# A change to a kernel

A Trainium2 kernel in raw Bass. Each change is traced through the code before it is run; then its result is given, and at the end why.

## The inputs

The reference program's inputs, by name, type and shape:

~~~text
L0_attn_x: float32 [8, 512, 128]
L0_attn_params: float32 [16, 36]
L0_attn_Wv: float32 [128, 128]
L0_attn_bv: float32 [128]
L0_attn_Wo: float32 [128, 128]
L0_attn_bo: float32 [128]
L0_ffn_ln1_w: float32 [2, 128]
L0_ffn_ln1_b: float32 [2, 128]
L0_ffn_ln2_w: float32 [2, 128]
L0_ffn_ln2_b: float32 [2, 128]
L0_ffn_wq: float32 [2, 128, 128]
L0_ffn_wk: float32 [2, 128, 128]
L0_ffn_wv: float32 [2, 128, 128]
L0_ffn_wo: float32 [2, 128, 128]
L0_ffn_bq: float32 [2, 128]
L0_ffn_bk: float32 [2, 128]
L0_ffn_bv: float32 [2, 128]
L0_ffn_bo: float32 [2, 128]
L0_ffn_gate_w: float32 [2, 128, 8]
L0_ffn_gate_b: float32 [2, 8]
L0_ffn_e_w1: float32 [2, 8, 128, 512]
L0_ffn_e_b1: float32 [2, 8, 512]
L0_ffn_e_w2: float32 [2, 8, 512, 128]
L0_ffn_e_b2: float32 [2, 8, 128]
L0_c: float32 [8, 128]
L0_wmod: float32 [128, 768]
~~~

## The kernel

This version passes the check below. Parts that the changes do not touch are left out, as marked.

~~~python
from contextlib import ExitStack
import concourse.bass as bass
from concourse import mybir
F32 = mybir.dt.float32
BF16 = mybir.dt.bfloat16
U32 = mybir.dt.uint32
I32 = mybir.dt.int32
ALU = mybir.AluOpType
ACT = mybir.ActivationFunctionType
AX_X = mybir.AxisListType.X
P = 128
EPS = 1e-5
# ... lines 13 to 16 left out
        self.s, self.first_batch, self.causal, self.own_k, self.stream = s, first_batch, causal, own_k, stream
        self.wq, self.wk, self.wv, self.bq, self.bk, self.bv = wq, wk, wv, bq, bk, bv
        self.hw, self.hb, self.n = hw, hb, n
def wait(eng, sem, value):
    if isinstance(value, int) and value <= 0:
        return
    eng.wait_ge(sem, value)
def adaln_block(nc, x_in, params, Wv, bv, Wo, bo, ln1_w, ln1_b, ln2_w, ln2_b, wq, wk, wv, wo, bq, bk, bv2, bo2,
                gate_w, gate_b, e_w1, e_b1, e_w2, e_b2, c_in, wmod, out):
    NB, S, D = x_in.shape
    H = params.shape[0]
    HD = D // H
    TC = S // P
    E = gate_w.shape[2]
    FF = e_w1.shape[3]
    FC = FF // P
    L = gate_w.shape[0]
    HG = 4
    G = H // HG
    PAIRS = H // 2
    STEPS = G * TC
    UNITS = STEPS * HG
    LAG = 8
# ... lines 40 to 49 left out
    STACK_DMAS = 2
    SHIFT_DMAS = 4
    with ExitStack() as ctx:
# ... lines 53 to 59 left out
        yr = sb("yr", [P, NB * S])
# ... lines 61 to 69 left out
        NROW = 12 + 2 * E * FC + 1 + L
        rows = sb("rows", [NROW, P])
        cols = sb("cols", [P, NROW])
        cols_regrouped = sb("cols_regrouped", [P, NROW])
        LN1W, LN1B, LN2W, LN2B, BQ, BK, B1, BV = 0, 2, 4, 6, 8, 10, 12, NROW - 1 - L
        bias_row = sb("bias_row", [P, 1 + L, P])
        gate_bias = sb("gate_bias", [P, L, E])
        gate_sb = sb("gate_sb", [P, L, E])
# ... lines 78 to 85 left out
        w1_sb = sb("w1_sb", [P, E, FF])
# ... lines 87 to 93 left out
        modB = sb("modB", [P, NB, 4, P])
        stats = sb("stats", [P, TC, 6])
        mean_var = sb("mean_var", [P, TC, 2])
        var_eps = sb("var_eps", [P, TC])
        rstd = sb("rstd", [P, TC])
        xn = sb("xn", [P, TC, P])
        hT = sb("hT", [P, S])
# ... lines 101 to 104 left out
        stacks = sb("stacks", [P, 6, PAIRS, S], BF16)
        Qs = [[stacks[:, 2 * n + a] for a in range(2)] for n in range(2)]
        Ks = [stacks[:, 4 + n] for n in range(2)]
# ... lines 108 to 131 left out
        y_sb = sb("y_sb", [P, TC, P])
        yT = sb("yT", [P, S])
        bias_gated = sb("bias_gated", [P, P])
        stats2 = sb("stats2", [P, TC, 6])
        mean_var2 = sb("mean_var2", [P, TC, 2])
        var_eps2 = sb("var_eps2", [P, TC])
        rstd2 = sb("rstd2", [P, TC])
# ... lines 139 to 167 left out
        banks = [psum(f"bank{n}") for n in range(8)]
        AV = banks[5]
        MA, MB = banks[6], banks[7]
        HB = banks[0:4]
        YB = banks[4:6]
        EARLY_LOADS = 16 * (2 + HD + 9)
        LATE_LOADS = 16 * (1 + 2 * L + 6)
        DVE_SILU = 2 * len(Vt) + 2 + 3
        DVE_CONDT = DVE_SILU + 4
        DVE_MODCOL = DVE_CONDT + 4
        DVE_MODROW = DVE_MODCOL + 10
        DVE_WEIGHTS = DVE_MODROW + 4
        ACT_MODB = 3 + NB
        s_ld = sem("early_loaded")
        s_late = sem("late_loaded")
# ... lines 183 to 188 left out
        s_dve0 = sem("dve_setup_chain")
        s_pe0 = sem("pe_setup")
        s_act0 = sem("act_setup")
# ... lines 192 to 202 left out
        outer = Phase(attention_names("o", ("wo_gated", "bias_gated", "stats2_done", "tail_chain", "tail_normed",
                                                       "tail_scaled", "tail_done", "mv2_chain")), first_batch=0, causal=False, own_k=False, stream=xr,
                      wq=tril_block[:, :], wk=None, wv=w_outer[:, 0, :], bq=None, bk=None, bv=cols[:, BV:BV + 1],
                      hw=None, hb=None, n=None)
        layer_sems = attention_names("l")
        layer = [Phase(layer_sems, first_batch=n * NB, causal=True, own_k=True, stream=yr,
                       wq=wq_sb[:, n, :], wk=wk_sb[:, n, :], wv=wv_sb[:, n, :],
                       bq=cols_regrouped[:, BQ + n:BQ + n + 1], bk=cols_regrouped[:, BK + n:BK + n + 1], bv=cols[:, BV + 1 + n:BV + 2 + n],
                       hw=cols[:, LN1W + n:LN1W + n + 1], hb=cols[:, LN1B + n:LN1B + n + 1], n=n) for n in range(2)]
        tok = {n: sem(f"t_{n}") for n in (
            "stats_done", "mv_chain", "rstd_chain", "xn_ready", "xT_ready", "hT_ready", "logits_ready", "logits_copied",
            "gap_ready", "gap_exp", "gate_chain", "combine_ready", "combine_T", "combineT_copied", "b2_ready",
            "b2_added", "hidden", "gelu_done", "expert_out", "accumulated")}
# ... lines 216 to 223 left out
        def tokens(stream, b, c=None):
            if c is None:
                return stream[:, bass.ds(b * S, S)].rearrange("p (c d) -> p c d", c=TC)
            return stream[:, bass.ds(b * S + c * P, P)]
        def batches(eng, ph, body):
# ... lines 229 to 235 left out
        def second_pass(i, q, prev, cur, k, lag):
            if k < lag:
                return i - 1, 1 - q, k + STEPS - lag, prev
            return i, q, k - lag, cur
        def first_banks(ph):
            return 3
        def bank_q(ph, v):
# ... lines 243 to 248 stand in the diff
            return weigh_lag(ph) - LAG
        def first_chunk(ph, k):
            return TC - 1 - k % TC if ph.causal else k % TC
        def first_width(ph, c):
            return (c + 1) * P if ph.causal else S
        def second_low(ph, c):
            return c * P if ph.causal else 0
        block = ctx.enter_context(nc.Block())
        @block.sync
        def _(sp):
# ... lines 259 to 310 left out
            def spill_q(ph, b):
                spill(ph, b, q_parts, q_dram, Q_RUNS, ph.s["q_split"], ph.s["q_spilled"])
            def spill_k(ph, b):
                if ph.own_k:
                    spill(ph, b, k_parts, k_dram, K_RUNS, ph.s["k_split"], ph.s["k_spilled"])
                else:
                    spill(ph, b, q_parts, k_dram, K_RUNS, ph.s["q_split"], ph.s["k_spilled"])
            def stack_q(ph, b, q):
                stack(ph, b, Qs[q], q_dram, ph.s["q_spilled"], ph.s["q_stacked"])
            def stack_k(ph, b, q):
                stack(ph, b, [Ks[q]] * 2, k_dram, ph.s["k_spilled"], ph.s["k_stacked"])
            def shift_rows(ph, b, q, g):
                sp.wait_ge(ph.s["shift_copied"], b * G + g + 1)
                sp.sem_inc(s_own_sp, 1)
# ... lines 325 to 356 stand in the diff
                    n = j * NSLOT + slot
                    sp.sem_inc(s_own_sp, 1)
                    e = sp.value_load(seq_idx[0:1, bass.ds(n, 1)], min_val=0, max_val=E - 1)
                    wait(sp, seq["accumulated"], n - NSLOT + 1)
                    sp.wait_ge(seq["picked"], 1)
# ... lines 362 to 372 left out
        def _(pool):
            chain = [0]
            def link(ins):
                chain[0] += 1
                ins.then_inc(s_pool0, 1)
                pool.wait_ge(s_pool0, chain[0])
# ... lines 379 to 430 left out
            def attention(ph):
                s = ph.s
                def prep(b, piece):
                    if piece == 1:
                        wait(pool, s["xT_ready"], b)
                    normalise(piece, xn[:, :, :], tokens(ph.stream, b - ph.first_batch), mean_var, s["stats_done"],
                              s["rstd_chain"], s["xn_ready"], var_eps, rstd, b)
# ... lines 438 to 450 left out
                def gate_wo(b):
                    wait(pool, s["out_proj"], b)
                    pool.tensor_tensor(wo_gated[:, :].unsqueeze(1), w_outer[:, 1, :].unsqueeze(1),
                                       modB[:, bass.ds(b, 1), 0, :], ALU.mult).then_inc(s["wo_gated"], 1)
                def tail(b):
# ... lines 456 to 463 left out
                    pool.tensor_tensor(t, t, modB[:, bass.ds(b, 1), 1, :].to_broadcast([P, TC, P]), ALU.add)\
                        .then_inc(s["tail_done"], 1)
                def split_q(b, piece):
                    split(piece, q_f, q_parts, s["qf_ready"], s["q_copied"], s["q_split_chain"], s["q_split"], b)
                def split_k(b, piece):
                    split(piece, k_f, k_parts, s["kf_ready"], s["k_copied"], s["k_split_chain"], s["k_split"], b)
                def mask(b, step):
                    wait(pool, s["exp_done"], b * UNITS + (step + 1) * HG)
# ... lines 472 to 515 stand in the diff
            tok_prep(0)
            tok_gap(0)
# ... lines 518 to 525 stand in the diff
            wait(pool, seq["rstd_chain"], 1)
            pool.tensor_tensor(rstd_all[:, :], ve_all[:, :], minus_half[:, :], ALU.pow).then_inc(seq["rstd_ready"], 1)
            wait(pool, seq["gap_ready"], 1)
            pool.tensor_tensor(gap_exp[0:NB, 0:1], e_const[0:NB, 0:1], gap[0:NB, 0:1], ALU.pow).then_inc(seq["gap_exp"], 1)
            def finish(b):
                wait(pool, seq["accumulated"], b * 2 + 2)
# ... lines 532 to 545 left out
        def _(act):
# ... lines 547 to 551 left out
            def attention(ph):
# ... lines 553 to 571 left out
                def copy_q(b):
                    done = [(s["q_stacked"], 16 * STACK_DMAS)] + ([] if ph.own_k else [(s["k_stacked"], 16 * STACK_DMAS)])
                    copy_proj(b, MA, q_f, q_parts, ph.bq, s["q_proj"], s["qf_ready"], s["q_copied"], s["q_split"], done)
                def copy_k(b):
                    copy_proj(b, MB, k_f, k_parts, ph.bk, s["k_proj"], s["kf_ready"], s["k_copied"], s["k_split"],
                              [(s["k_stacked"], 16 * STACK_DMAS)])
                def exp(b, step, n):
                    u = step * HG + n
                    act.wait_ge(s["scores_k"], b * UNITS + u + 1)
                    wait(act, s["av_done"], b * STEPS + step + 1 - (TC if ph.causal else 2))
                    w = S - second_low(ph, step % TC)
                    act.activation(probs(ph, step)[:, n, :], bank_k(ph, u)[:, 0:w], ACT.Exp, scale=SCALE).then_inc(s["exp_done"], 1)
                def copy_av(b, g):
                    act.wait_ge(s["av_done"], b * STEPS + TC * (g + 1))
                    wait(act, s["heads_sel"], b * G + g - 1)
                    act.activation(av_sb[g % 2][:, :], AV[:, :], ACT.Copy).then_inc(s["av_copied"], 1)
                def copy_v(b, q):
                    act.wait_ge(s["v_proj"], b + 1)
                    wait(act, s["av_done"], (b - 1) * STEPS)
                    act.activation(Vt[q][:, :, :, 0:HD].rearrange("p c h d -> p (c h) d"),
                                   MA[:, :].rearrange("p (n d) -> p n d", d=HD), ACT.Copy).then_inc(s["v_ready"], 1)
# ... lines 593 to 642 stand in the diff
                        if f == 0:
                            wait(act, tok["expert_out"], b * E + e - 1)
                        act.activation(hid[e % 2][:, f, :], HB[f][:, :], ACT.Gelu,
                                       bias=cols[:, B1 + u:B1 + u + 1]).then_inc(tok["gelu_done"], 1)
            tok_hT(0)
            tok_experts(0)
            tok_hT(1)
# ... lines 650 to 658 stand in the diff
                act.activation(hT_all[:, b * S:(b + 1) * S], (MA, MB)[b % 2][:, :], ACT.Identity, bias=cols[:, LN2B + 1:LN2B + 2],
                               scale=cols[:, LN2W + 1:LN2W + 2], accum_out=hsum[:, b:b + 1]).then_inc(seq["hT_ready"], 1)
            def seq_experts(j):
                for slot in range(NSLOT):
# ... lines 663 to 665 left out
                    for f in range(FC):
                        act.wait_ge(seq["hidden"], n * FC + f + 1)
                        act.activation(hid[slot % 2][:, f, :], HB[f][:, :], ACT.Gelu,
                                       bias=b1_slot[slot][:, f:f + 1]).then_inc(seq["gelu_done"], 1)
# ... lines 670 to 673 left out
        def _(dve):
            chain = [0]
            def link(ins):
                chain[0] += 1
                ins.then_inc(s_dve0, 1)
                dve.wait_ge(s_dve0, chain[0])
# ... lines 680 to 742 left out
            def attention(ph):
                s = ph.s
                def stats_of(b):
                    if ph is outer:
                        dve.wait_ge(s_x, 16 * (NB - 1))
                    wait(dve, s["xn_ready"], b)
                    statistics(ph.stream, b - ph.first_batch, stats, mean_var, s["mv_chain"], s["stats_done"], b)
# ... lines 750 to 773 left out
                def copy_shift(b, g):
                    dve.wait_ge(s["max_T"], b * G + g + 1)
                    wait(dve, rows_shifted(ph, g), (b * (G // 2) + g // 2) * (16 * SHIFT_DMAS))
                    dve.tensor_copy(shift[g % 2][:, :], MA[:, :].bitcast(BF16)[0:2 * HG, 0:S]).then_inc(s["shift_copied"], 1)
                def normalise_heads(b, g):
# ... lines 779 to 784 left out
                    dve.tensor_tensor(y_sb[:, :, 32 * g:32 * g + 32].rearrange("p c (h d) -> p c h d", d=HD),
                                      m[:, :, 0:32].rearrange("p c (h d) -> p c h d", d=HD),
                                      recip[:, :, :].unsqueeze(3).to_broadcast([P, TC, HG, HD]), ALU.mult)\
                        .then_inc(s["y_ready"], 1)
                def residual(b):
                    dve.wait_ge(s["out_proj"], b + 1)
                    dve.wait_ge(s["bias_added"], b + 1)
                    t = tokens(ph.stream, b - ph.first_batch)
                    dve.tensor_tensor(t, MA[:, :].rearrange("p (c d) -> p c d", c=TC), t, ALU.add)\
                        .then_inc(s["residual_done"], 1)
                def tail_stats(b):
# ... lines 796 to 831 stand in the diff
                for c in range(nc_):
                    dve.max(t8[0:rows_, c, :], lg[0:rows_, c, :]).then_inc(s_chain, 1)
                settled(s_chain, n0 + nc_)
                for c in range(nc_):
# ... lines 836 to 842 stand in the diff
                lg = logits[:, :, :]
                dve.tensor_tensor(lg, MB[:, 0:TC * E].rearrange("p (c e) -> p c e", c=TC),
# ... lines 845 to 849 left out
            def tok_gate_b(b):
                s_, n = tok["gate_chain"], [b * GC + 2 * TC]
                def step(ins):
# ... lines 853 to 874 left out
                dve.tensor_copy(combineT[:, :], MA[0:E, :]).then_inc(tok["combineT_copied"], 1)
# ... lines 876 to 879 left out
                dve.tensor_tensor(t, MB[:, :].rearrange("p (c d) -> p c d", c=TC), t, ALU.add).then_inc(tok["b2_added"], 1)
            def tok_accumulate(b, e):
                dve.wait_ge(tok["expert_out"], b * E + e + 1)
                if e > 0:
                    dve.wait_ge(tok["accumulated"], b * E + e)
                if e == 3:
                    dve.wait_ge(tok["b2_added"], b + 1)
                for c in range(TC):
                    t = tokens(yr, b, c)
# ... lines 889 to 895 stand in the diff
                tok_combineT(i)
                for e in range(1, E):
                    tok_accumulate(i, e - 1)
                    if e == 1 and nxt:
# ... lines 900 to 905 stand in the diff
            tok_gate_a(0)
# ... lines 907 to 916 stand in the diff
            dve.wait_ge(seq["mv_chain"], NB * TC)
# ... lines 918 to 920 left out
            for b in range(NB):
                wait(dve, seq["xT_ready"], b - 1)
                for c in range(TC):
                    n = b * TC + c
                    ins = dve.tensor_scalar(seq_xn[b % 2][:, c, :], yr[:, n * P:(n + 1) * P], mv_all[:, n, 0:1],
# ... lines 926 to 974 left out
        def _(pe):
# ... lines 976 to 987 left out
            for m in range(2):
                ins = pe.matmul(MA[:, 384 + m * NB:384 + (m + 1) * NB], wmod_sb[:, m * P:(m + 1) * P], condT[:, :],
# ... lines 990 to 992 left out
            def spread_modulation():
                pe.wait_ge(s_dve0, DVE_MODROW)
                for b in range(NB):
                    if b >= 4:
                        pe.wait_ge(s_act0, ACT_MODB - NB + b - 3)
                    pe.matmul(banks[1 + b % 4][:, :], batch_row[:, b, :], mod_row[:, :, :].rearrange("b a d -> b (a d)"),
                              start=True, stop=True).then_inc(s_pe0, 1)
                pe.wait_ge(s_act0, ACT_MODB)
                pe.wait_ge(s_dve0, DVE_WEIGHTS)
                pe.wait_ge(s_late, LATE_LOADS)
            def transposed(bank, src, chunks=TC, rows_=P):
# ... lines 1004 to 1014 stand in the diff
                    for c in range(TC):
                        ins = pe.transpose(MA[:, :].bitcast(BF16)[0:2 * HG, c * P:(c + 1) * P],
                                           shift_tok[g % 2][:, c, :, :].rearrange("p a h -> p (a h)"), identb[:, :])
                    ins.then_inc(s["max_T"], 1)
                    freed["A"] = (s["shift_copied"], b * G + g + 1)
                def normed_T(b):
                    take("B")
                    pe.wait_ge(s["xn_ready"], b + 1)
                    transposed(MB, xn).then_inc(s["xT_ready"], 1)
                    freed["B"] = (s["hT_ready"], b + 1)
                def project_q(b):
                    take("A")
                    pe.wait_ge(s["hT_ready"], b + 1)
                    pe.matmul(MA[:, :], ph.wq, hT[:, :], start=True, stop=True).then_inc(s["q_proj"], 1)
                    freed["A"] = (s["q_copied"], b + 1)
                def project_k(b):
                    take("B")
                    pe.wait_ge(s["hT_ready"], b + 1)
                    pe.matmul(MB[:, :], ph.wk, hT[:, :], start=True, stop=True).then_inc(s["k_proj"], 1)
                    freed["B"] = (s["k_copied"], b + 1)
                def project_v(b):
# ... lines 1036 to 1049 left out
                def heads_T(b):
                    take("B")
                    pe.wait_ge(s["y_ready"], b * G + G)
                    transposed(MB, y_sb).then_inc(s["yT_done"], 1)
                    freed["B"] = (s["yT_copied"], b + 1)
# ... lines 1055 to 1076 left out
                def second(b, q, step, n):
# ... lines 1078 to 1085 left out
                def weigh(b, q, step):
# ... lines 1087 to 1089 left out
                    if ph.causal:
                        pe.wait_ge(s["masked"], b * STEPS + step + 1)
                    if step == 0:
                        pe.wait_ge(s["v_ready"], b + 1)
                    if c == 0:
                        wait(pe, s["av_copied"], b * G + g)
                    for n in range(HG):
# ... lines 1097 to 1164 stand in the diff
                for f in range(FC):
                    wait(pe, sems["gelu_done"], n * FC + f - FC + 1)
                    pe.matmul(HB[f][:, :], w1[:, f * P:(f + 1) * P], x, start=True, stop=True).then_inc(sems["hidden"], 1)
            def expert_down(sems, n, par, w2):
                pe.wait_ge(sems["gelu_done"], n * FC + FC)
                wait(pe, sems["accumulated"], n - 1)
                for c in range(TC):
                    for f in range(FC):
# ... lines 1173 to 1183 stand in the diff
                    if e == 2:
                        pe.wait_ge(tok["combineT_copied"], i + 1)
                        pe.wait_ge(tok["logits_copied"], i + 1)
                        for c in range(TC):
                            ins = pe.matmul(MB[:, c * P:(c + 1) * P], combineT[:, c * P:(c + 1) * P], b2_sb[:, :],
                                            start=True, stop=True)
# ... lines 1190 to 1195 stand in the diff
                        expert_down(tok, i * E - 1, (E - 1) % 2, w2_sb[:, E - 1, :, :])
                if nxt:
                    tok_logits(i + 1)
            tok_normed_T(0)
            tok_logits(0)
# ... lines 1201 to 1210 stand in the diff
                wait(pe, seq["hT_ready"], b - 1)
                transposed((MA, MB)[b % 2], seq_xn[b % 2]).then_inc(seq["xT_ready"], 1)
            pe.wait_ge(seq["hT_ready"], NB)
            pe.matmul(MA[0:NB, 0:E], hsum[:, :], gate_sb[:, 1, :], start=True, stop=True).then_inc(seq["logits_ready"], 1)
            pe.wait_ge(seq["both_ready"], 2)
            pe.matmul(MB[:, 0:4 * NB], ones8[:, :], seq_both[:, :, :, :].rearrange("p m b k -> p (m b k)"),
# ... lines 1217 to 1251 left out
~~~

## The check

Each version is built for the chip and then run in the instruction-level simulator with its race detector on. The run must end, and the outputs must be finite and agree with the reference within bounds. A version can fail by a data race, a semaphore race, a deadlock, NaN or inf, wrong values, a read of memory that it has not written, or a refusal by the build. The simulator fills memory that was never written with NaN and refuses most reads of bytes that still belong to an earlier tile.

## Change 1, to the kernel above

~~~diff
--- before.py
+++ after.py
@@ -243,6 +243,10 @@
             return banks[v % first_banks(ph)]
         def bank_k(ph, u):
             return banks[first_banks(ph) + u % (5 - first_banks(ph))]
+        def handed_over(eng, ph, b, *counts):
+            if ph is layer[0] and isinstance(b, int) and b == 0:
+                for name, count in counts:
+                    eng.wait_ge(outer.s[name], count)
         def weigh_lag(ph):
             return LAG + 2 if ph.causal else LAG + 1
         def select_step(ph):
@@ -325,32 +329,47 @@
                 for n in range(HG):
                     sp.dma_start(Qs[q][n % 2][SHIFT_ROW:SHIFT_ROW + 2, 2 * g + n // 2, :], shift[g % 2][n::HG, :]).then_inc(rows_shifted(ph, g), 16)
             def attention(ph):
-                n = ph.first_batch
-                spill_q(ph, n)
-                spill_k(ph, n)
-                stack_q(ph, n, 0)
-                stack_k(ph, n, 0)
-                def body(i, q, prev, cur, nxt):
-                    if prev:
-                        shift_rows(ph, i - 1, 1 - q, 3)
-                    if cur:
-                        shift_rows(ph, i, q, 0)
-                    if nxt:
-                        spill_q(ph, i + 1)
-                    if cur:
-                        shift_rows(ph, i, q, 1)
-                    if nxt:
-                        spill_k(ph, i + 1)
-                    if nxt:
-                        stack_q(ph, i + 1, 1 - q)
-                    if cur:
-                        shift_rows(ph, i, q, 2)
-                    if nxt:
-                        stack_k(ph, i + 1, 1 - q)
-                batches(sp, ph, body)
-            attention(outer)
-            attention(layer[0])
-            attention(layer[1])
+                def ready(piece, b, q):
+                    if piece == "spill_q":
+                        spill_q(ph, b)
+                    if piece == "spill_k":
+                        spill_k(ph, b)
+                    if piece == "stack_q":
+                        handed_over(sp, ph, b, ("scores_k", (NB - 1) * UNITS))
+                        stack_q(ph, b, q)
+                    if piece == "stack_k":
+                        stack_k(ph, b, q)
+                def run(follow=None):
+                    def next_ready(piece, i, q, cur, nxt):
+                        if nxt:
+                            ready(piece, i + 1, 1 - q)
+                        elif cur and follow:
+                            follow(piece)
+                    def body(i, q, prev, cur, nxt):
+                        if prev:
+                            shift_rows(ph, i - 1, 1 - q, 3)
+                        if cur:
+                            shift_rows(ph, i, q, 0)
+                        next_ready("spill_q", i, q, cur, nxt)
+                        if cur:
+                            shift_rows(ph, i, q, 1)
+                        next_ready("spill_k", i, q, cur, nxt)
+                        next_ready("stack_q", i, q, cur, nxt)
+                        if cur:
+                            shift_rows(ph, i, q, 2)
+                        next_ready("stack_k", i, q, cur, nxt)
+                    batches(sp, ph, body)
+                return ready, run
+            ready_outer, run_outer = attention(outer)
+            ready0, run0 = attention(layer[0])
+            ready1, run1 = attention(layer[1])
+            for piece in ("spill_q", "spill_k", "stack_q", "stack_k"):
+                ready_outer(piece, 0, 0)
+            run_outer(lambda piece: ready0(piece, 0, 0))
+            run0()
+            for piece in ("spill_q", "spill_k", "stack_q", "stack_k"):
+                ready1(piece, NB, 0)
+            run1()
             sp.wait_ge(seq["picked"], 1)
             def fill_slots(j):
                 for slot in range(NSLOT):
@@ -472,44 +491,59 @@
                     block_ = probs(ph, step)[:, :, 0:P]
                     pool.affine_select(out=block_, in_=block_, compare_op=ALU.is_ge, fill=0.0, base=0,
                                        pattern=[[0, HG], [1, P]], channel_multiplier=-1).then_inc(s["masked"], 1)
-                for piece in range(3):
-                    prep(ph.first_batch, piece)
-                for piece in range(3):
-                    split_q(ph.first_batch, piece)
-                for piece in range(3 if ph.own_k else 0):
-                    split_k(ph.first_batch, piece)
-                if ph is outer:
-                    link(pool.memset(stacks[:, 2:4], 0.0))
-                    link(pool.memset(Ks[1][:], 1.0))
-                    pool.wait_ge(s_act0, ACT_MODB)
-                    pool.wait_ge(s_late, LATE_LOADS)
-                def body(i, q, prev, cur, nxt):
-                    for k in range(STEPS):
-                        b, _, step, on = second_pass(i, q, prev, cur, k, LAG)
-                        if on and ph.causal:
-                            mask(b, step)
-                        if k < 3 and nxt:
-                            prep(i + 1, k)
-                        if k == 3 and cur:
-                            bias(i, q)
-                        if 5 <= k < 8 and nxt:
-                            split_q(i + 1, k - 5)
-                        if 8 <= k < 11 and nxt and ph.own_k:
-                            split_k(i + 1, k - 8)
-                    if prev and ph is outer:
-                        tail(i - 1)
-                    if cur and ph is outer:
-                        gate_wo(i)
-                batches(pool, ph, body)
-            attention(outer)
+                def ready(piece, b, q):
+                    what, n = piece
+                    if what == "xn":
+                        handed_over(pool, ph, b, ("xT_ready", NB))
+                        prep(b, n)
+                    if what == "q":
+                        split_q(b, n)
+                    if what == "k" and ph.own_k:
+                        split_k(b, n)
+                def run(follow=None):
+                    def next_ready(piece, i, q, cur, nxt):
+                        if nxt:
+                            ready(piece, i + 1, 1 - q)
+                        elif cur and follow:
+                            follow(piece)
+                    def body(i, q, prev, cur, nxt):
+                        for k in range(STEPS):
+                            b, _, step, on = second_pass(i, q, prev, cur, k, LAG)
+                            if on and ph.causal:
+                                mask(b, step)
+                            if k < 3:
+                                next_ready(("xn", k), i, q, cur, nxt)
+                            if k == 3 and cur:
+                                bias(i, q)
+                            if 5 <= k < 8:
+                                next_ready(("q", k - 5), i, q, cur, nxt)
+                            if 8 <= k < 11:
+                                next_ready(("k", k - 8), i, q, cur, nxt)
+                        if prev and ph is outer:
+                            tail(i - 1)
+                        if cur and ph is outer:
+                            gate_wo(i)
+                    batches(pool, ph, body)
+                return ready, run
+            READY = [(what, n) for what in ("xn", "q", "k") for n in range(3)]
+            ready_outer, run_outer = attention(outer)
+            ready0, run0 = attention(layer[0])
+            ready1, run1 = attention(layer[1])
+            for piece in READY:
+                ready_outer(piece, 0, 0)
+            link(pool.memset(stacks[:, 2:4], 0.0))
+            link(pool.memset(Ks[1][:], 1.0))
+            pool.wait_ge(s_act0, ACT_MODB)
+            pool.wait_ge(s_late, LATE_LOADS)
+            run_outer(lambda piece: ready0(piece, 0, 0))
             wait(pool, outer.s["residual_done"], NB)
-            attention(layer[0])
+            run0()
             wait(pool, layer[0].s["residual_done"], NB)
             def tok_prep(b):
                 wait(pool, tok["xT_ready"], b)
                 for piece in range(3):
-                    normalise(piece, xn[:, :, :], tokens(yr, b), mean_var, tok["stats_done"], tok["rstd_chain"],
-                              tok["xn_ready"], var_eps, rstd, b)
+                    normalise(piece, y_sb[:, :, :], tokens(yr, b), mean_var2, tok["stats_done"], tok["rstd_chain"],
+                              tok["xn_ready"], var_eps2, rstd2, b)
             def tok_gap(b):
                 wait(pool, tok["gap_ready"], b + 1)
                 pool.tensor_tensor(gap_exp[:, :], e_const[:, :], gap[:, :], ALU.pow).then_inc(tok["gap_exp"], 1)
@@ -518,8 +552,10 @@
             with pool.Fori(0, NB - 1) as i:
                 tok_prep(i + 1)
                 tok_gap(i + 1)
+            for piece in READY:
+                ready1(piece, NB, 0)
             wait(pool, tok["accumulated"], NB * E)
-            attention(layer[1])
+            run1()
             wait(pool, layer[1].s["residual_done"], 2 * NB)
             wait(pool, seq["aggregated"], NB * TC)
             pool.tensor_scalar(ve_all[:, :], mv_all[:, :, 1], EPS, None, ALU.add).then_inc(seq["rstd_chain"], 1)
@@ -593,50 +629,76 @@
                 def copy_yT(b):
                     act.wait_ge(s["yT_done"], b + 1)
                     act.activation(yT[:, :], MB[:, :], ACT.Identity, bias=ph.bv).then_inc(s["yT_copied"], 1)
-                if ph is outer:
-                    act.wait_ge(s_dve0, DVE_MODCOL)
-                copy_hT(ph.first_batch)
-                copy_q(ph.first_batch)
-                if ph.own_k:
-                    copy_k(ph.first_batch)
-                copy_v(ph.first_batch, 0)
-                if ph is outer:
-                    for b in range(NB):
-                        act.wait_ge(s_pe0, 8 + b)
-                        act.activation(modB[:, b, :, :].rearrange("p a d -> p (a d)"), banks[1 + b % 4][:, :], ACT.Copy)\
-                            .then_inc(s_act0, 1)
                 sel = select_step(ph)
-                def body(i, q, prev, cur, nxt):
-                    for k in range(STEPS):
-                        b, _, step, on = second_pass(i, q, prev, cur, k, LAG)
-                        if on:
-                            for n in range(HG):
-                                exp(b, step, n)
-                        b, _, step, on = second_pass(i, q, prev, cur, k, weigh_lag(ph))
-                        if on and step % TC == TC - 1:
-                            copy_av(b, step // TC)
-                        if k == 3 and nxt:
-                            copy_hT(i + 1)
-                        if k == 4 and nxt:
-                            copy_q(i + 1)
-                        if k == 5 and nxt and ph.own_k:
-                            copy_k(i + 1)
-                        if k == weigh_lag(ph) and nxt:
-                            copy_v(i + 1, 1 - q)
-                        if k == LAG + sel + 1 and prev:
-                            copy_yT(i - 1)
-                batches(act, ph, body)
-            attention(outer)
+                def ready(piece, b, q):
+                    if piece == "hT":
+                        handed_over(act, ph, b, ("v_proj", NB))
+                        copy_hT(b)
+                    if piece == "q":
+                        handed_over(act, ph, b, ("q_split", NB), ("q_stacked", NB * 16 * STACK_DMAS),
+                                    ("k_stacked", NB * 16 * STACK_DMAS))
+                        copy_q(b)
+                    if piece == "k" and ph.own_k:
+                        copy_k(b)
+                    if piece == "v":
+                        handed_over(act, ph, b, ("av_done", (NB - 1) * STEPS))
+                        copy_v(b, q)
+                def run(follow=None):
+                    def next_ready(piece, i, q, cur, nxt):
+                        if nxt:
+                            ready(piece, i + 1, 1 - q)
+                        elif cur and follow:
+                            follow(piece)
+                    def body(i, q, prev, cur, nxt):
+                        for k in range(STEPS):
+                            b, _, step, on = second_pass(i, q, prev, cur, k, LAG)
+                            if on:
+                                for n in range(HG):
+                                    exp(b, step, n)
+                            b, _, step, on = second_pass(i, q, prev, cur, k, weigh_lag(ph))
+                            if on and step % TC == TC - 1:
+                                copy_av(b, step // TC)
+                            if k == 3:
+                                next_ready("hT", i, q, cur, nxt)
+                            if k == 4:
+                                next_ready("q", i, q, cur, nxt)
+                            if k == 5:
+                                next_ready("k", i, q, cur, nxt)
+                            if k == weigh_lag(ph):
+                                next_ready("v", i, q, cur, nxt)
+                            if k == LAG + sel + 1 and prev:
+                                copy_yT(i - 1)
+                    batches(act, ph, body)
+                return ready, run
+            READY = ("hT", "q", "k", "v")
+            ready_outer, run_outer = attention(outer)
+            ready0, run0 = attention(layer[0])
+            ready1, run1 = attention(layer[1])
+            act.wait_ge(s_dve0, DVE_MODCOL)
+            for piece in READY:
+                ready_outer(piece, 0, 0)
+            for b in range(NB):
+                act.wait_ge(s_pe0, 8 + b)
+                act.activation(modB[:, b, :, :].rearrange("p a d -> p (a d)"), banks[1 + b % 4][:, :], ACT.Copy)\
+                    .then_inc(s_act0, 1)
+            run_outer(lambda piece: ready0(piece, 0, 0))
             act.wait_ge(outer.s["residual_done"], NB)
-            attention(layer[0])
+            run0()
             act.wait_ge(layer[0].s["residual_done"], NB)
             def tok_hT(b):
                 act.wait_ge(tok["xT_ready"], b + 1)
                 wait(act, tok["hidden"], b * E * FC)
-                act.activation(hT[:, :], MA[:, :], ACT.Identity, bias=cols[:, LN2B:LN2B + 1],
+                act.activation(yT[:, :], MA[:, :], ACT.Identity, bias=cols[:, LN2B:LN2B + 1],
                                scale=cols[:, LN2W:LN2W + 1]).then_inc(tok["hT_ready"], 1)
-            def tok_experts(b):
+            def tok_experts(b, follow=None):
                 for e in range(E):
+                    if follow and e == 5:
+                        follow("hT")
+                    if follow and e == 6:
+                        follow("q")
+                        follow("k")
+                    if follow and e == 7:
+                        follow("v")
                     for f in range(FC):
                         u = e * FC + f
                         act.wait_ge(tok["hidden"], b * (E * FC) + u + 1)
@@ -650,9 +712,9 @@
             with act.Fori(1, NB - 1) as i:
                 tok_experts(i)
                 tok_hT(i + 1)
-            tok_experts(NB - 1)
+            tok_experts(NB - 1, lambda piece: ready1(piece, NB, 0))
             act.wait_ge(tok["accumulated"], NB * E)
-            attention(layer[1])
+            run1()
             act.wait_ge(layer[1].s["residual_done"], 2 * NB)
             for b in range(NB):
                 act.wait_ge(seq["xT_ready"], b + 1)
@@ -796,36 +858,47 @@
                     dve.wait_ge(s["residual_done"], b + 1)
                     wait(dve, s["tail_done"], b + 1)
                     statistics(xr, b, stats2, mean_var2, s["mv2_chain"], s["stats2_done"], b)
-                if ph is not outer:
-                    stats_of(ph.first_batch)
                 sel = select_step(ph)
-                def body(i, q, prev, cur, nxt):
-                    for k in range(STEPS):
-                        if k == 0 and prev:
-                            split_max(i - 1, G - 1)
-                        elif k and k % TC == 0 and cur:
-                            split_max(i, k // TC - 1)
-                        for n in range(HG):
-                            if cur:
-                                maxima(i, k, n)
-                            if n == 1 and k == 0 and prev:
-                                copy_shift(i - 1, G - 1)
-                            elif n == 1 and k and k % TC == 0 and cur:
-                                copy_shift(i, k // TC - 1)
-                        if k == 0 and nxt:
-                            stats_of(i + 1)
-                        if prev and k % TC == sel and k <= sel + 2 * TC:
-                            normalise_heads(i - 1, k // TC + 1)
-                        if k == LAG + sel + 2 and prev:
-                            residual(i - 1)
-                        if k == LAG + sel + 3 and prev and ph is outer:
-                            tail_stats(i - 1)
-                        if k == sel + LAG + TC and cur:
-                            normalise_heads(i, 0)
-                batches(dve, ph, body)
-            attention(outer)
+                def ready(piece, b, q):
+                    handed_over(dve, ph, b, ("xn_ready", NB), ("tail_done", 2))
+                    stats_of(b)
+                def run(follow=None):
+                    def next_ready(piece, i, q, cur, nxt):
+                        if nxt:
+                            ready(piece, i + 1, 1 - q)
+                        elif cur and follow:
+                            follow(piece)
+                    def body(i, q, prev, cur, nxt):
+                        for k in range(STEPS):
+                            if k == 0 and prev:
+                                split_max(i - 1, G - 1)
+                            elif k and k % TC == 0 and cur:
+                                split_max(i, k // TC - 1)
+                            for n in range(HG):
+                                if cur:
+                                    maxima(i, k, n)
+                                if n == 1 and k == 0 and prev:
+                                    copy_shift(i - 1, G - 1)
+                                elif n == 1 and k and k % TC == 0 and cur:
+                                    copy_shift(i, k // TC - 1)
+                            if k == 0:
+                                next_ready("stats", i, q, cur, nxt)
+                            if prev and k % TC == sel and k <= sel + 2 * TC:
+                                normalise_heads(i - 1, k // TC + 1)
+                            if k == LAG + sel + 2 and prev:
+                                residual(i - 1)
+                            if k == LAG + sel + 3 and prev and ph is outer:
+                                tail_stats(i - 1)
+                            if k == sel + LAG + TC and cur:
+                                normalise_heads(i, 0)
+                    batches(dve, ph, body)
+                return ready, run
+            _, run_outer = attention(outer)
+            ready0, run0 = attention(layer[0])
+            ready1, run1 = attention(layer[1])
+            run_outer(lambda piece: ready0(piece, 0, 0))
             dve.wait_ge(outer.s["tail_done"], NB + 1)
-            attention(layer[0])
+            run0()
             dve.wait_ge(layer[0].s["residual_done"], NB)
             def top_two(lg, t8, ti, tif, gp, s_chain, n0, rows_, nc_):
                 dve.sem_inc(s_own_dve, 1)
@@ -836,7 +909,7 @@
                     dve.max_index(ti[0:rows_, c, :], t8[0:rows_, c, :], lg[0:rows_, c, :]).then_inc(s_chain, 1)
             def tok_stats(b):
                 wait(dve, tok["xn_ready"], b)
-                statistics(yr, b, stats, mean_var, tok["mv_chain"], tok["stats_done"], b)
+                statistics(yr, b, stats2, mean_var2, tok["mv_chain"], tok["stats_done"], b)
             GC = 2 * TC + 8
             def tok_gate_a(b):
                 dve.wait_ge(tok["logits_ready"], b + 1)
@@ -889,7 +962,7 @@
                     ins = dve.scalar_tensor_tensor(t, YB[e % 2][:, c * P:(c + 1) * P], combine[:, c, e:e + 1], t,
                                                    ALU.mult, ALU.add)
                 ins.then_inc(tok["accumulated"], 1)
-            def tok_body(i, prev, nxt):
+            def tok_body(i, prev, nxt, follow=None):
                 if prev:
                     tok_accumulate(i - 1, E - 1)
                 tok_gate_b(i)
@@ -900,6 +973,9 @@
                         tok_stats(i + 1)
                     if e == 3:
                         tok_b2(i)
+                    if e == 4 and follow:
+                        dve.wait_ge(tok["accumulated"], E)
+                        follow("stats")
                 if nxt:
                     tok_gate_a(i + 1)
             tok_stats(0)
@@ -907,10 +983,10 @@
             tok_body(0, False, True)
             with dve.Fori(1, NB - 1) as i:
                 tok_body(i, True, True)
-            tok_body(NB - 1, True, False)
+            tok_body(NB - 1, True, False, lambda piece: ready1(piece, NB, 0))
             tok_accumulate(NB - 1, E - 1)
             dve.wait_ge(tok["accumulated"], NB * E)
-            attention(layer[1])
+            run1()
             dve.wait_ge(layer[1].s["residual_done"], 2 * NB)
             for n in range(NB * TC):
                 dve.bn_stats(stats_all[:, n, :], yr[:, n * P:(n + 1) * P]).then_inc(seq["mv_chain"], 1)
@@ -1004,11 +1080,11 @@
                 for c in range(chunks):
                     ins = pe.transpose(bank[0:rows_, c * P:(c + 1) * P], src[:, c, :], ident[:, :])
                 return ins
+            freed = {"A": (s_dve0, DVE_MODCOL), "B": (s_act0, 3)}
+            def take(bank):
+                wait(pe, *freed[bank])
             def attention(ph):
                 s = ph.s
-                freed = {}
-                def take(bank):
-                    wait(pe, *freed[bank])
                 def max_T(b, g):
                     take("A")
                     pe.wait_ge(s["shift_split"], b * G + g + 1)
@@ -1097,68 +1173,80 @@
                         ins = pe.matmul(AV[32 * n:32 * n + 32, lo:S], Vt[q][:, c, g * HG + n, :],
                                         probs(ph, step)[:, n, :], start=(c == 0), stop=(c == TC - 1))
                     ins.then_inc(s["av_done"], 1)
-                if ph is outer:
-                    freed["A"], freed["B"] = (s_dve0, DVE_MODCOL), (s_act0, 3)
-                else:
-                    freed["A"] = freed["B"] = (None, 0)
-                normed_T(ph.first_batch)
-                project_q(ph.first_batch)
-                if ph.own_k:
-                    project_k(ph.first_batch)
-                project_v(ph.first_batch)
-                if ph is outer:
-                    spread_modulation()
                 sel = select_step(ph)
-                def body(i, q, prev, cur, nxt):
-                    if prev:
-                        freed["A"] = (s["shift_copied"], (i - 1) * G + G - 1)
-                        freed["B"] = (s["y_ready"], (i - 1) * G + 1)
-                    for k in range(STEPS):
-                        b2, q2, step2, on2 = second_pass(i, q, prev, cur, k, LAG)
-                        b3, q3, step3, on3 = second_pass(i, q, prev, cur, k, weigh_lag(ph))
-                        for n in range(HG):
-                            if on2:
-                                second(b2, q2, step2, n)
-                            if cur:
-                                first(i, q, k, n)
-                            if n == 1:
-                                if on3:
-                                    weigh(b3, q3, step3)
-                                if k == 0 and prev:
-                                    max_T(i - 1, G - 1)
-                                elif k and k % TC == 0 and cur:
-                                    max_T(i, k // TC - 1)
-                        if k == 3 and nxt:
-                            normed_T(i + 1)
-                        if k == 4 and nxt:
-                            project_q(i + 1)
-                        if prev and k % TC == sel and k <= sel + 2 * TC:
-                            select_heads(i - 1, k // TC + 1)
-                        if k == 5 and nxt and ph.own_k:
-                            project_k(i + 1)
-                        if k == weigh_lag(ph) and nxt:
-                            project_v(i + 1)
-                        if k == LAG + sel + 1 and prev:
-                            heads_T(i - 1)
-                        if k == LAG + sel + 2 and prev:
-                            project_out(i - 1, 1 - q)
-                        if k == sel + LAG + TC and cur:
-                            select_heads(i, 0)
-                batches(pe, ph, body)
-            attention(outer)
+                def ready(piece, b, q):
+                    if piece == "xT":
+                        normed_T(b)
+                    if piece == "q":
+                        project_q(b)
+                    if piece == "k" and ph.own_k:
+                        project_k(b)
+                    if piece == "v":
+                        project_v(b)
+                def run(follow=None):
+                    def next_ready(piece, i, q, cur, nxt):
+                        if nxt:
+                            ready(piece, i + 1, 1 - q)
+                        elif cur and follow:
+                            follow(piece)
+                    def body(i, q, prev, cur, nxt):
+                        if prev:
+                            freed["A"] = (s["shift_copied"], (i - 1) * G + G - 1)
+                            freed["B"] = (s["y_ready"], (i - 1) * G + 1)
+                        for k in range(STEPS):
+                            b2, q2, step2, on2 = second_pass(i, q, prev, cur, k, LAG)
+                            b3, q3, step3, on3 = second_pass(i, q, prev, cur, k, weigh_lag(ph))
+                            for n in range(HG):
+                                if on2:
+                                    second(b2, q2, step2, n)
+                                if cur:
+                                    first(i, q, k, n)
+                                if n == 1:
+                                    if on3:
+                                        weigh(b3, q3, step3)
+                                    if k == 0 and prev:
+                                        max_T(i - 1, G - 1)
+                                    elif k and k % TC == 0 and cur:
+                                        max_T(i, k // TC - 1)
+                            if k == 3:
+                                next_ready("xT", i, q, cur, nxt)
+                            if k == 4:
+                                next_ready("q", i, q, cur, nxt)
+                            if prev and k % TC == sel and k <= sel + 2 * TC:
+                                select_heads(i - 1, k // TC + 1)
+                            if k == 5:
+                                next_ready("k", i, q, cur, nxt)
+                            if k == weigh_lag(ph):
+                                next_ready("v", i, q, cur, nxt)
+                            if k == LAG + sel + 1 and prev:
+                                heads_T(i - 1)
+                            if k == LAG + sel + 2 and prev:
+                                project_out(i - 1, 1 - q)
+                            if k == sel + LAG + TC and cur:
+                                select_heads(i, 0)
+                    batches(pe, ph, body)
+                return ready, run
+            READY = ("xT", "q", "k", "v")
+            ready_outer, run_outer = attention(outer)
+            ready0, run0 = attention(layer[0])
+            ready1, run1 = attention(layer[1])
+            for piece in READY:
+                ready_outer(piece, 0, 0)
+            spread_modulation()
+            run_outer(lambda piece: ready0(piece, 0, 0))
             pe.wait_ge(outer.s["residual_done"], NB)
-            attention(layer[0])
+            run0()
             pe.wait_ge(layer[0].s["residual_done"], NB)
             pe.wait_ge(s_w, 32)
             def tok_normed_T(b):
                 pe.wait_ge(tok["xn_ready"], b + 1)
                 wait(pe, tok["combineT_copied"], b)
-                transposed(MA, xn).then_inc(tok["xT_ready"], 1)
+                transposed(MA, y_sb).then_inc(tok["xT_ready"], 1)
             def tok_logits(b):
                 pe.wait_ge(tok["hT_ready"], b + 1)
                 wait(pe, tok["b2_added"], b)
                 for c in range(TC):
-                    ins = pe.matmul(MB[:, c * E:(c + 1) * E], hT[:, c * P:(c + 1) * P], gate_sb[:, 0, :],
+                    ins = pe.matmul(MB[:, c * E:(c + 1) * E], yT[:, c * P:(c + 1) * P], gate_sb[:, 0, :],
                                     start=True, stop=True)
                 ins.then_inc(tok["logits_ready"], 1)
             def expert_up(sems, n, w1, x):
@@ -1173,11 +1261,11 @@
                         ins = pe.matmul(YB[par][:, c * P:(c + 1) * P], hid[par][:, f, c * P:(c + 1) * P], w2[:, f, :],
                                         start=(f == 0), stop=(f == FC - 1))
                 ins.then_inc(sems["expert_out"], 1)
-            def tok_body(i, prev, nxt):
+            def tok_body(i, prev, nxt, follow=None):
                 for e in range(E):
                     if e == 0:
                         pe.wait_ge(tok["hT_ready"], i + 1)
-                    expert_up(tok, i * E + e, w1_sb[:, e, :], hT[:, :])
+                    expert_up(tok, i * E + e, w1_sb[:, e, :], yT[:, :])
                     if e == 1:
                         pe.wait_ge(tok["combine_ready"], i + 1)
                         transposed(MA, combine, rows_=E).then_inc(tok["combine_T"], 1)
@@ -1190,6 +1278,14 @@
                         ins.then_inc(tok["b2_ready"], 1)
                     if e == E - 1 and nxt:
                         tok_normed_T(i + 1)
+                    if e == 4 and follow:
+                        freed["A"], freed["B"] = (tok["combineT_copied"], NB), (tok["b2_added"], NB)
+                        follow("xT")
+                    if e == 5 and follow:
+                        follow("q")
+                        follow("k")
+                    if e == 6 and follow:
+                        follow("v")
                     if e:
                         expert_down(tok, i * E + e - 1, (e - 1) % 2, w2_sb[:, e - 1, :, :])
                     elif prev:
@@ -1201,10 +1297,10 @@
             tok_body(0, False, True)
             with pe.Fori(1, NB - 1) as i:
                 tok_body(i, True, True)
-            tok_body(NB - 1, True, False)
+            tok_body(NB - 1, True, False, lambda piece: ready1(piece, NB, 0))
             expert_down(tok, NB * E - 1, (E - 1) % 2, w2_sb[:, E - 1, :, :])
             pe.wait_ge(tok["accumulated"], NB * E)
-            attention(layer[1])
+            run1()
             pe.wait_ge(layer[1].s["residual_done"], 2 * NB)
             for b in range(NB):
                 pe.wait_ge(seq["xn_ready"], b + 1)
~~~

### Trace

1. The hunks, in order.
- Helpers: `handed_over(eng, ph, b, *counts)`, extra waits on `outer.s` only for `layer[0]`, integer `b == 0`.
- sp: `attention` now returns `ready, run`. Batch 0 of `layer[0]` is spilled and stacked inside the outer phase's last body (q_dram, k_dram, Qs[0], Ks[0]). `ready1` follows `run0()`.
- pool: same split (xn, var_eps, rstd, q_parts, k_parts). `tok_prep` moves to y_sb, mean_var2, var_eps2, rstd2. `ready1` pieces sit before the `accumulated` wait.
- act: same split (hT, q_f, k_f, Vt). `tok_hT` writes yT. `tok_experts` calls `follow` at e = 5, 6, 7.
- dve: same split (stats, mean_var). `tok_stats` uses stats2/mean_var2. `tok_body` follows with "stats" at e = 4.
- pe: `freed` is shared by the phases. The token block reads y_sb and yT. `tok_body` follows at e = 4 (xT), 5 (q, k) and 6 (v), each before `expert_down`.

2. When `follow` runs in the outer phase. `elif cur and follow` needs a body with a current batch and no next one, so i = NB-1. `ready0(piece, 0, 0)` uses parity 0. The body of `batches` is left out; that batch NB-1 has q = 1 follows only if NB is even, which the printed lines do not show directly. The guards `(NB - 1) * UNITS` and `(NB - 1) * STEPS` fit that case: they cover everything up to batch NB-2, the last user of parity 0.

3. Is Qs[0] or Ks[0] overwritten while batch NB-2 still reads it? `handed_over(sp, ph, b, ("scores_k", (NB - 1) * UNITS))` precedes `stack_q`. With LAG = 8, batch NB-2's second pass ends at k = 7 of body NB-1, so the count can be met there. The Trainium skill's TensorE page states that matmuls complete in program order, so the first-pass reads are over as well. `stack_k` comes later on the same sequencer, behind the same wait. Closed.

4. Can layer[0]'s spill overwrite q_dram or k_dram, or copy_q overwrite q_f, too early? Act waits for `q_split` NB and for `q_stacked` and `k_stacked` at `NB * 16 * STACK_DMAS` before `copy_q(0)`. `spill_q` sits behind `q_split`, which sits behind `qf_ready`, so it inherits those waits. `copy_k` follows `copy_q` on act, so `spill_k` inherits them too. The outer stacks of batch NB-1 were issued in body NB-2, so the waits can be met. Closed, subject to the bodies of `copy_proj`, `split` and `spill`, which are left out.

5. The other first-hand-over buffers.
- hT: act waits for outer `v_proj` NB, the last outer projection.
- Vt[0]: act waits for `av_done` (NB-1)*STEPS. `weigh_lag(outer)` is 9, so PE reaches that count at k = 8, ahead of act's "v" at k = 9.
- mean_var: dve waits for `xn_ready` NB.
- yr batch 0: dve waits for `tail_done` 2; the final wait `NB + 1` over NB tails shows one early increment, so 2 means tail 0 is done.
- xn: pool waits for `xT_ready` NB.
All these counts come from body NB-2 or from early steps of body NB-1. Closed.

6. Banks MA and MB at that hand-over. In the last outer body sel = 1. At k = 3 `normed_T(0)` takes B; at k = 4 `project_q` takes A. At k = 5 `select_heads` is issued before `project_k`, and `take("B")` uses the dictionary as left by whatever took B last. The epilogue resets A to `(NB-1)*G + G-1`, which is `max_T(NB-1, 2)` at k = 12, after `project_v` at k = 9 and `project_out` at k = 11. It resets B to `(NB-1)*G + 1`, the head selection at k = 13. These are the last users of the two banks. Closed as far as the printed lines go; `select_heads` and `project_out` are left out.

7. The renamed token buffers. Pool writes y_sb after `layer[0].s["residual_done"]` NB, which follows `out_proj` and so the last `heads_T`. Act writes yT after the same count. dve writes mean_var2 after outer `tail_done` NB+1. Shapes agree: y_sb and xn are [P, TC, P], yT and hT are [P, S]. `run1()` reuses y_sb and yT only after `tok["accumulated"]` NB*E. Closed.

8. The second hand-over, on PE. In `tok_body(NB-1, True, False, follow)` trip e = 4 issues, in order: `expert_up(tok, i * E + 4, ...)`; then `follow("xT")`; then `expert_down(tok, i * E + e - 1, ...)`, that is n = i*E + 3. `follow("xT")` is `normed_T(NB)` of layer[1], which holds `pe.wait_ge(s["xn_ready"], b + 1)`, so `xn_ready` must reach NB+1. The semaphores are `layer_sems`, shared with layer[0], which ran NB batches; `run0()` has no follow. The count therefore stands at NB, and the missing one must come from pool's `ready1(("xn", n), NB, 0)`.

9. What does that pool piece need? `prep(NB, piece)` passes `s["stats_done"]` and mean_var to `normalise`. Its body is left out, but it normalises with the statistics of this batch and is handed their semaphore. layer[0] signalled statistics for its own NB batches only. Those for batch NB come from dve's `follow("stats")`, which is `stats_of(NB)`.

10. Where is dve's follow? In `for e in range(1, E)` the trip begins with `tok_accumulate(i, e - 1)`, and `if e == 4 and follow:` comes later in the trip. Trip 4 therefore first runs `tok_accumulate(NB-1, 3)`, whose first line is `dve.wait_ge(tok["expert_out"], b * E + e + 1)` = (NB-1)*E + 4.

11. Has that count been reached by then? `expert_down` n ends with `ins.then_inc(sems["expert_out"], 1)`, so count (NB-1)*E + 4 is the increment of n = (NB-1)*E + 3. Counting trips: e = 1 issues n = i*E, e = 2 issues i*E + 1, e = 3 issues i*E + 2, leaving `expert_out` at i*E + 3. The next increment is the `expert_down` of trip e = 4, behind `follow("xT")` on PE's own stream.

12. Could the reorder window help? The Trainium skill's TensorE page allows only LDWEIGHTS to be pulled ahead; matmuls stay in program order, and a wait ahead of them in the stream holds them. The cycle is: PE `normed_T(NB)` waits for pool's `xn_ready`; pool waits for dve's `stats_done`; dve waits for `expert_out` (NB-1)*E + 4; that increment stands behind PE's wait. Nothing else raises any of the three counts. The run stops there on every schedule.

13. Remaining places. dve's added `wait_ge(tok["accumulated"], E)` asks only for batch 0 and would be met. Act's `follow("hT")` at e = 5 waits for `xT_ready` NB+1 and is stuck behind the same cycle. sp's `ready1` waits for `q_split` and stalls too. MA and MB are guarded by `combineT_copied` NB and `b2_added` NB, both within reach: `tok_b2` is in dve's trip 3. No further fault appears.

14. Weighing. The first hand-over closes in the printed lines, with the riskiest part in omitted helpers, and no race shows there. The cycle of steps 8 to 12 is certain on every schedule, because PE puts the wait one `expert_down` too early for dve's place in its loop. The forecast is a deadlock in the last token batch.

Verdict before the run: it deadlocks (chance of passing: 3 in 100).

### Result

The version deadlocked.

~~~text
DeadlockException: Deadlock detected!
simulate(): machine quiescent with 17 timeline(s) still parked — deadlock:
  Core 0: PL waits for DVE, DVE waits for PE, PE waits for PL.
  The program has branches, so an instruction said to be still to come may never run.
  Core 0: PL is stuck at I-1948 (TensorScalarPtr, kernel.py:431): l_stats_done (Sem165) is 8 and must be >= 9. DVE I-9885 (BNStatsAggregate, kernel.py:756) would add 1, but comes 15 instructions after I-9867, where DVE is stuck; 3 more instructions would add to it.
  Core 0: DVE is stuck at I-9867 (Even
~~~

## Trying a fix

Steps 8 to 12 found it. PL at I-1948 is pool's `ready1` needing `l_stats_done` 9 with 8 reached. The DVE line is cut after I-9867, likely step 10's `expert_out` wait. The repair must issue `follow("stats")` before trip 4's accumulation; DVE trip 3 does, keeping PE's order.

~~~diff
--- before.py
+++ after.py
@@ -974,5 +974,5 @@
                     if e == 3:
                         tok_b2(i)
-                    if e == 4 and follow:
+                    if e == 3 and follow:
                         dve.wait_ge(tok["accumulated"], E)
                         follow("stats")
~~~

DVE trip 3 needs only `expert_out` i*E + 3, which PE raises before trip 4, and `b2_ready` from PE trip 2. Statistics, pool's `xn_ready` and PE's `normed_T(NB)` can then follow. `accumulated` E already covers batch 0, and `stats2` and `mean_var2` keep the token statistics apart. The act and PE pieces at trips 5 to 7 also line up. What remains is a race or wait hidden in omitted helpers at this second hand-over, which has never run; success is likely. Chance of passing: 84 in 100.

The patched version passed the check.

The pass confirms that the cycle is gone and that the second hand-over ends without a race in the simulator; the patched version was not run on a chip. The patch cures the fault and gives up no piece of the change. "The repair must issue" is too strong: by the printed lines, moving PE's `follow("xT")` to trip 5 would break this cycle too (not run). "DVE trip 3 needs only" omits `accumulated` and `xn_ready`, both within reach. PE's increment of `b2_ready` in trip 2 is printed, but DVE's wait for it would stand in left-out lines. "The act and PE pieces at trips 5 to 7" is false for PE: its pieces stand at trips 4, 5 and 6, and only act's at 5 to 7.

## Why change 1 failed

The rule, from the code: work queued behind a wait cannot satisfy that wait. Before the change, PE, DVE, Pool and act each waited for `tok["accumulated"]` at NB*E before `attention(layer[1])`, so no token work stood behind a layer[1] wait. The Trainium skill's page on debugging hangs lists unsatisfiable semaphore waits as a cause of hangs, so a chip would hang as well (not run).

The trace in hindsight. The forecast was right, and by the real cause; steps 8 to 12 decided it.

Step 12 is false in "Nothing else raises any of the three counts": the message has "3 more instructions would add to it" for `l_stats_done`, and PE's later `expert_down` calls also raise `expert_out`. On PE, DVE and Pool the later increments of the three counts stand behind each engine's own blocked wait, so the cycle holds. Step 5 is also false in "All these counts come from body NB-2 or from early steps of body NB-1": `tail_done` 2 comes from `tail(0)`, which Pool issues in body 1. That is earlier still, so the step's conclusion stands.

The result settles NB = 8, so the even NB that step 2 left open holds, and it confirms Pool's wait on `stats_done`, which step 9 inferred with `normalise` left out. Steps 4 and 6 also rested on left-out helpers. The run got through that first hand-over before it stopped, with no race reported, and the patched version passed with those lines unchanged.

To carry over. When work of a next phase is threaded into the loops of several engines, check for each inserted wait that the increments it needs can be reached, along their producers' streams and through the waits there, without anything the waiting engine issues after that wait.
